# A change to a kernel

A Trainium2 kernel in raw Bass. Each change is traced through the code before it is run; then its result is given, and at the end why.

## The inputs

The reference program's inputs, by name, type and shape:

~~~text
L0_attn_x: float32 [4, 1024, 256]
L0_attn_Wqkvg: float32 [1024, 256]
L0_attn_bqkvg: float32 [1024]
L0_attn_wave_frequency: float32 [16]
L0_attn_wave_damping: float32 [16]
L0_attn_wave_phase: float32 [16]
L0_attn_field_coupling: float32 [16, 16]
L0_attn_Wout: float32 [256, 256]
L0_attn_bout: float32 [256]
L0_ffn_w_gate: float32 [704, 256]
L0_ffn_w_up: float32 [704, 256]
L0_ffn_w_down: float32 [256, 704]
L1_attn_w_qkv: float32 [256, 768]
L1_attn_w_out: float32 [256, 256]
L1_attn_b_out: float32 [256]
L1_ffn_Wr: float32 [256, 8]
L1_ffn_Wg: float32 [8, 256, 512]
L1_ffn_Wu: float32 [8, 256, 512]
L1_ffn_Wd: float32 [8, 512, 256]
L1_ffn_Sg: float32 [256, 512]
L1_ffn_Su: float32 [256, 512]
L1_ffn_Sd: float32 [512, 256]
~~~

## The kernel

This version passes the check below. Parts that the changes do not touch are left out, as marked.

~~~python
import concourse.bass as bass
from concourse import mybir
from contextlib import ExitStack
F32 = mybir.dt.float32
F32R = mybir.dt.float32r
BF16 = mybir.dt.bfloat16
U32, U16 = mybir.dt.uint32, mybir.dt.uint16
ALU = mybir.AluOpType
ACT = mybir.ActivationFunctionType
AX = mybir.AxisListType
P = 128
B, N, D = 4, 1024, 256
T = B * N
NT = T // P
TB = N // P
KD = D // P
NCH = T // 512
CH = 512
HEADS, G = 16, 512
HD = D // HEADS
LAST = G - 2
EPS = 1e-5
SCALE = D ** -0.5
TWO_PI = 6.2831850
ROUND = 12582912.0
C_ID, C_IOTA, C_CAUSAL, C_CHAN = 0, 128, 640, 896
C_HALF = 912
C_EPS = 920
C_TRI, C_ONE, C_DOWN = 928, 1056, 1184
C_END = 1192
FF = 704
FFP = 768
FT = FFP // P
E = 8
EH = 512
EW = 2 * KD * EH + EH // P * D
SLOT = 2 * EW
EARLY = 6
NE = 2 * NT + E - 1
PLACE = (0, 1, 6, 7, 4, 5, 2, 3)
NP = NT // 2
BLK = 16
BELOW_ONE = 1 - 2.0 ** -24
def wait(eng, sem, n):
    if not isinstance(n, int) or n > 0:
        eng.wait_ge(sem, n)
def live(u, first, end):
    return not isinstance(u, int) or first <= u < end
def halves(c, h):
    return c // 2 * 3 + h if isinstance(c, int) else (c - h) + (c - h) // 2 + h
def build(nc, cst, xT, x, wqkvgT, wave_cols, bias_cols, coupling_rows, woutT, bout, wgu_rows, wd_rows, wqk_T, wo_rows, bo, wr, experts, out, last=4):
    ctx = ExitStack()
    with ctx:
        place = {"at": 0, "top": 0}
        def sb(name, shape, dt=F32):
            size = 4
            for s in shape[1:]:
                size *= s
            t = nc.alloc_sbuf_tensor_at(name, shape, dt, offset=base + place["at"])
            place["at"] += (size + 31) // 32 * 32
            place["top"] = max(place["top"], place["at"])
            return t
        def sem(name):
            return ctx.enter_context(nc.semaphore(name))
        arena = ctx.enter_context(nc.sbuf_tensor("arena", [P, 206 * 1024 // 4], F32))
        base = nc.sbuf_base - 206 * 1024
        PS = ctx.enter_context(nc.psum_tensor("PS", [P, 8, 512], F32))
        X = sb("X", [P, NT, D])
        C = sb("C", [P, C_END])
        ident = C[:, C_ID:C_ID + P]
        st6 = sb("st6", [P, 8, 6])
        mv = sb("mv", [P, 8, 2])
        rstd = sb("rstd", [P, 8])
        zrow = sb("zrow", [P, D])
        kept = place["at"]
        XS = nc.dram_tensor("tokens_by_expert", [NE * P, D], F32).ap()
        YS = nc.dram_tensor("expert_outputs", [NE * P, D], F32).ap()
# ... lines 78 to 85 left out
        QG = sb("QG", [P, KD, 2, N])
        DEP = sb("DEP", [P, KD, CH])
# ... lines 88 to 103 left out
        woraw = sb("woraw", [P, KD, D])
        print("wave attention ends at", place["at"])
        place["at"] = kept
        WGh, WGl = sb("WGh", [P, 2 * KD, FFP], F32R), sb("WGl", [P, 2 * KD, FFP], F32R)
        WDh, WDl = sb("WDh", [P, FT, D], F32R), sb("WDl", [P, FT, D], F32R)
        wrow = sb("wrow", [P, 3, 2 * FFP])
        wsc, winv = sb("wsc", [P, 2 * FFP // BLK]), sb("winv", [P, 2 * FFP // BLK])
        wq1, wq2 = sb("wq1", [P, 2 * FFP]), sb("wq2", [P, 2 * FFP], BF16)
        bx, bm, bsc = sb("bx", [P, 2, 2 * D]), sb("bm", [P, 2, 2 * D], BF16), sb("bsc", [P, 2, 2 * D // BLK])
        hx, hm, hsc = sb("hx", [P, 2, 2 * FF]), sb("hm", [P, 2, 2 * FF], BF16), sb("hsc", [P, 2, 2 * FF // BLK])
        binv, hinv = sb("binv", [P, 2 * D // BLK]), sb("hinv", [P, 2 * FF // BLK])
        bq, hq = sb("bq", [P, 2 * D]), sb("hq", [P, 2, 2, FFP])
        bxh, bxl = sb("bxh", [P, 2, 2, KD, P], F32R), sb("bxl", [P, 2, 2, KD, P], F32R)
        hs, hu, hv = (sb(n, [P, 2, FF]) for n in ("hs", "hu", "hv"))
        hth, htl = sb("hth", [P, 2, FT, P], F32R), sb("htl", [P, 2, FT, P], F32R)
        bmv, brs, bnm = sb("bmv", [P, 2, 2, 2]), sb("brs", [P, 2, 2]), sb("bnm", [P, 2, 2])
        print("feed-forward ends at", place["at"])
        (ld_b, wq_a, wq_b, wt, wt_hi, wt_lo, xq_a, xq_b, xt, xt_hi, xt_lo, gu, silu, hmul, hq_a, hq_b, ht, ht_hi, ht_lo,
         down, b_sum, b_mv, b_rs, b_ln, up_, hv_used) = (sem("b_" + n) for n in (
            "ld", "wq_a", "wq_b", "wt", "wt_hi", "wt_lo", "xq_a", "xq_b", "xt", "xt_hi", "xt_lo", "gu", "silu", "hmul",
            "hq_a", "hq_b", "ht", "ht_hi", "ht_lo", "down", "sum", "mv", "rs", "ln", "up", "hv_used"))
        place["at"] = kept
        cw = sb("cw", [P, 3, KD, D])
        cwh, cwl = sb("cwh", [P, 3, KD, D], F32R), sb("cwl", [P, 3, KD, D], F32R)
        QKh, QKl = sb("QKh", [P, 2, KD, D], F32R), sb("QKl", [P, 2, KD, D], F32R)
        ob2 = sb("ob2", [P, D])
        XTh, XTl = sb("XTh", [P, 2, KD, P + CH], F32R), sb("XTl", [P, 2, KD, P + CH], F32R)
        YTh, YTl = sb("YTh", [P, 2, KD, CH], F32R), sb("YTl", [P, 2, KD, CH], F32R)
        Zh, Zl = sb("Zh", [P, 2, 5, D], F32R), sb("Zl", [P, 2, 5, D], F32R)
        xc = sb("xc", [P, 2, 4, D])
        c_xc = sem("c_xc")
        sc = sb("sc", [P, 4, D])
        sneg, ssum, sinv = (sb(n, [P, 4]) for n in ("sneg", "ssum", "sinv"))
        PTh, PTl = sb("PTh", [P, 4, D], F32R), sb("PTl", [P, 4, D], F32R)
        print("windowed attention ends at", place["at"])
# ... lines 139 to 148 left out
        gate = sb("gate", [P, 2, NT])
        of_tile = sb("of_tile", [P, NE + 1], mybir.dt.int32)
        cum_tiles = sb("cum_tiles", [P, E], mybir.dt.int32)
        heh, hel = sb("heh", [P, 2, 4, P], F32R), sb("hel", [P, 2, 4, P], F32R)
        xe = sb("xe", [P, 2, D])
        ye = sb("ye", [P, 2, D])
        print("experts end at", place["at"])
        place["at"] = kept
        dxc = sb("dxc", [P, 2, 4, D])
        DTh, DTl = sb("DTh", [P, 2, KD, CH], F32R), sb("DTl", [P, 2, KD, CH], F32R)
        Hh, Hl = sb("Hh", [P, 4, CH], F32R), sb("Hl", [P, 4, CH], F32R)
        gs, hb = sb("gs", [P, 2, EH]), sb("hb", [P, 2, EH])
        xeh, xel = sb("xeh", [P, 2, KD, P], F32R), sb("xel", [P, 2, KD, P], F32R)
        slot_at = place["at"]
        EWs = sb("EWs", [P, 2 * SLOT], F32R)
# ... lines 164 to 176 left out
        SH = sb("SH", [P, 4 * EARLY, D])
# ... lines 178 to 206 left out
        def _(sp):
# ... lines 208 to 224 left out
            if last >= 2:
                sp.wait_ge(ln_done, B)
                for i in range(2):
                    sp.dma_start(wrow[:, i], wgu_rows[:, i]).then_inc(ld_b, 16)
                sp.dma_start(wrow[:, 2], wd_rows).then_inc(ld_b, 16)
            if last >= 3:
                sp.wait_ge(b_ln, NT // 2)
                sp.dma_start(cw[:, 0:2], wqk_T).then_inc(c_ld, 16)
                sp.dma_start(cw[:, 2], wo_rows).then_inc(c_ld, 16)
                sp.dma_start(ob2[:], bo.partition_broadcast(P)).then_inc(c_ld, 16)
            if last >= 4:
                sp.dma_start(raw[:, 1], experts[E]).then_inc(d_raw, 16)
                sp.dma_start(wrr[:], wr).then_inc(d_ld, 16)
                sp.dma_start(raw[:, 0], experts[0]).then_inc(d_raws[0], 16)
                sp.wait_ge(d_shi, 1)
# ... lines 240 to 265 left out
        def _(act):
# ... lines 267 to 351 left out
            def x_high(u, par):
                act.wait_ge(xt, u + 1)
                wait(act, gu, 2 * (u - 1))
                act.activation(bxh[:, par].rearrange("p t k c -> p (t k c)"), PS[:, 4], ACT.Copy).then_inc(xt_hi, 1)
            def gate_up(t, i):
                act.wait_ge(gu, t + 1)
                wait(act, hmul, t - 1)
                act.activation(hs[:, i].rearrange("p (a c) -> p a c", a=2), PS[:, 0:2, 0:FF // 2], ACT.Silu).then_inc(silu, 1)
                act.activation(hu[:, i].rearrange("p (a c) -> p a c", a=2), PS[:, 2:4, 0:FF // 2], ACT.Copy).then_inc(up_, 1)
            def h_high(t, i):
                act.wait_ge(ht, t + 1)
                wait(act, down, t - 1)
                act.activation(hth[:, i].rearrange("p a c -> p (a c)"),
                               PS[:, 5:7].rearrange("p a c -> p (a c)")[:, 0:FFP], ACT.Copy).then_inc(ht_hi, 1)
            def normalise(v, par):
                act.wait_ge(b_rs, v + 1)
                for i in range(2):
                    last_ = act.activation(X[:, 2 * v + i], X[:, 2 * v + i], ACT.Identity, scale=brs[:, par, i:i + 1], bias=bnm[:, par, i:i + 1])
                last_.then_inc(b_ln, 1)
            def step(u, par):
                if live(u, 3, NP + 3):
                    h_high(2 * u - 5, 1)
                if live(u, 4, NP + 4):
                    normalise(u - 4, par)
                if live(u, 0, NP):
                    gate_up(2 * u, 0)
                if live(u, -1, NP - 1):
                    x_high(u + 1, 1 - par)
                if live(u, 2, NP + 2):
                    h_high(2 * u - 4, 0)
                if live(u, 0, NP):
                    gate_up(2 * u + 1, 1)
            for u in range(-1, 4):
                step(u, u % 2)
            with act.Fori(2, NP // 2 - 1) as r:
                step(2 * r, 0)
                step(2 * r + 1, 1)
            for u in range(NP - 2, NP + 4):
                step(u, u % 2)
            if last < 3:
                return
            act.wait_ge(b_ln, NT // 2)
            act.preload_act_table(ACT.Exp)
            act.wait_ge(c_ld, 48)
            act.activation(cwh[:].rearrange("p a k c -> p (a k c)"), cw[:].rearrange("p a k c -> p (a k c)"), ACT.Copy).then_inc(c_whi, 1)
            for j in range(2):
                act.wait_ge(c_wp, j + 1)
                act.activation(QKh[:, j].rearrange("p k c -> p (k c)"), PS[:, j], ACT.Copy, scale=(SCALE, 1.0)[j]).then_inc(c_whi2, 1)
            def prepare(c, h):
                act.wait_ge(c_xt, c + 1)
                act.activation(XTh[:, h, :, P:], PS[:, 0:2], ACT.Copy).then_inc(c_xhi, 1)
                if h == 1:
                    act.activation(XTh[:, 1, :, 0:P], XTh[:, 0, :, CH:].bitcast(F32), ACT.Copy).then_inc(c_xhi, 1)
                act.wait_ge(c_y, c + 1)
                act.activation(YTh[:, h], PS[:, 2:4], ACT.Copy).then_inc(c_yhi, 1)
                act.wait_ge(c_z, c + 1)
                act.activation(Zh[:, h, 1:].rearrange("p (a t) d -> p a (t d)", a=2), PS[:, 0:2], ACT.Copy).then_inc(c_zhi, 1)
                if h == 1:
                    act.activation(Zh[:, 1, 0], Zh[:, 0, 4].bitcast(F32), ACT.Copy).then_inc(c_zhi, 1)
            def attend(c, h):
                for w in range(4):
                    if w % 2 == 0:
                        act.wait_ge(c_max, 2 * c + w // 2 + 1)
                    act.activation(sc[:, w], sc[:, w], ACT.Exp, bias=sneg[:, w:w + 1], accum_out=ssum[:, w:w + 1]).then_inc(c_exp, 1)
                for w in range(2):
                    act.wait_ge(c_pt, 2 * c + w + 1)
                    wait(act, c_pv, 2 * c)
                    act.activation(PTh[:, 2 * w:2 * w + 2].rearrange("p a c -> p (a c)"), PS[:, 6 + w], ACT.Copy).then_inc(c_phi, 1)
            prepare(0, 0)
            with act.Fori(0, B - 1) as b:
                prepare(2 * b + 1, 1)
                attend(2 * b, 0)
                prepare(2 * b + 2, 0)
                attend(2 * b + 1, 1)
            if last >= 4:
                act.wait_ge(d_raw, 16)
                act.activation(SWh[:], raw[:, 1], ACT.Copy).then_inc(d_shi, 1)
                act.wait_ge(d_ld, 16)
                act.activation(wrh[:], wrr[:], ACT.Copy).then_inc(d_shi, 1)
            prepare(NCH - 1, 1)
            attend(NCH - 2, 0)
            attend(NCH - 1, 1)
            if last < 4:
                return
            def x_high(n, h, bank):
                act.wait_ge(d_xt, n + 1)
                act.activation(DTh[:, h], PS[:, bank:bank + 2], ACT.Copy).then_inc(d_xhi, 1)
# ... lines 439 to 513 left out
        def _(pool):
# ... lines 515 to 592 left out
            def step(u, par):
                if live(u, -1, NP - 1):
                    x_grid(u + 1, 1 - par)
                if live(u, 2, NP + 2):
                    h_grid(u - 2, par)
                if live(u, 0, NP):
                    hidden(u)
                if live(u, 3, NP + 3):
                    deviation(u - 3, 1 - par)
# ... lines 602 to 607 left out
                step(u, u % 2)
            if last < 3:
                return
            pool.wait_ge(b_ln, NT // 2)
            pool.memset(XTh[:, 0, :, 0:P].bitcast(F32), 0.0)
            pool.memset(XTl[:, 0, :, 0:P].bitcast(F32), 0.0).then_inc(c_bias, 1)
            pool.wait_ge(c_ld, 48)
            def bias2(c, h):
                wait(pool, c_xt, c - 1 if h else c)
                rows = X[:, bass.ds(4 * c, 4)]
                pool.tensor_tensor(xc[:, h], rows, zrow[:, :].unsqueeze(1).to_broadcast([P, 4, D]), ALU.add).then_inc(c_xc, 1)
                pool.drain()
                pool.tensor_tensor(rows, rows, ob2[:, :].unsqueeze(1).to_broadcast([P, 4, D]), ALU.add).then_inc(c_bias, 1)
            def deviation2(c):
                pool.wait_ge(c_mv, c + 1)
                pool.tensor_tensor(rstd[:, 0:4], mv[:, 0:4, 1], C[:, C_EPS:C_EPS + 4], ALU.add)
                pool.drain()
                pool.tensor_tensor(rstd[:, 0:4], rstd[:, 0:4], C[:, C_HALF:C_HALF + 4], ALU.pow).then_inc(c_rs, 1)
            bias2(0, 0)
            with pool.Fori(0, B - 1) as b:
                for h in range(2):
                    bias2(2 * b + h + 1, 1 - h)
                    deviation2(2 * b + h)
            bias2(NCH - 1, 1)
            deviation2(NCH - 2)
            deviation2(NCH - 1)
            if last < 4:
                return
            def split_expert(e):
# ... lines 637 to 687 left out
        def _(dve):
# ... lines 689 to 904 left out
            def x_low(u, par):
                dve.wait_ge(xt_hi, u + 1)
                dve.tensor_tensor(bxl[:, par].rearrange("p t k c -> p (t k c)"), PS[:, 4],
                                  bxh[:, par].rearrange("p t k c -> p (t k c)").bitcast(F32), ALU.subtract).then_inc(xt_lo, 1)
# ... lines 909 to 912 left out
            def residual(v):
                wait(dve, b_rs, v - 1)
                dve.wait_ge(down, 2 * v + 2)
                rows = X[:, bass.ds(2 * v, 2)]
                dve.tensor_tensor(rows, PS[:, 7].rearrange("p (t d) -> p t d", d=D), rows, ALU.add).then_inc(b_sum, 1)
            def statistics(v, par):
                dve.drain()
                for i in range(2):
                    dve.bn_stats(st6[:, i], X[:, 2 * v + i])
                dve.drain()
                for i in range(2):
                    last_ = dve.bn_aggr(bmv[:, par, i], st6[:, i])
                last_.then_inc(b_mv, 1)
# ... lines 926 to 947 left out
                    to_grid(*grid)
                if live(u, 3, NP + 3):
                    statistics(u - 3, 1 - par)
            for u in range(-2, 4):
                step(u, u % 2)
            with dve.Fori(2, NP // 2 - 1) as r:
                step(2 * r, 0)
                step(2 * r + 1, 1)
            for u in range(NP - 2, NP + 3):
                step(u, u % 2)
            if last < 3:
                return
            dve.wait_ge(b_ln, NP)
            dve.wait_ge(c_whi, 1)
            dve.tensor_tensor(cwl[:].rearrange("p a k c -> p (a k c)"), cw[:].rearrange("p a k c -> p (a k c)"),
                              cwh[:].rearrange("p a k c -> p (a k c)").bitcast(F32), ALU.subtract).then_inc(c_wlo, 1)
            for j in range(2):
                dve.wait_ge(c_whi2, j + 1)
                dve.scalar_tensor_tensor(QKl[:, j].rearrange("p k c -> p (k c)"), PS[:, j], (SCALE, 1.0)[j],
                                         QKh[:, j].rearrange("p k c -> p (k c)").bitcast(F32), ALU.mult, ALU.subtract).then_inc(c_wlo2, 1)
            def prepare(c, h):
                dve.wait_ge(c_xhi, halves(c, h) + 1)
                dve.tensor_tensor(XTl[:, h, :, P:], PS[:, 0:2], XTh[:, h, :, P:].bitcast(F32), ALU.subtract).then_inc(c_xlo, 1)
                if h == 1:
                    dve.tensor_copy(XTl[:, 1, :, 0:P], XTl[:, 0, :, CH:].bitcast(F32)).then_inc(c_xlo, 1)
                dve.wait_ge(c_yhi, c + 1)
                dve.tensor_tensor(YTl[:, h], PS[:, 2:4], YTh[:, h].bitcast(F32), ALU.subtract).then_inc(c_ylo, 1)
                dve.wait_ge(c_zhi, halves(c, h) + 1)
                dve.tensor_tensor(Zl[:, h, 1:].rearrange("p (a t) d -> p a (t d)", a=2), PS[:, 0:2],
                                  Zh[:, h, 1:].rearrange("p (a t) d -> p a (t d)", a=2).bitcast(F32), ALU.subtract).then_inc(c_zlo, 1)
                if h == 1:
                    dve.tensor_copy(Zl[:, 1, 0], Zl[:, 0, 4].bitcast(F32)).then_inc(c_zlo, 1)
            def attend(c, h):
                for w in range(2):
                    dve.wait_ge(c_sim, 2 * c + w + 1)
                    if w == 0:
                        wait(dve, c_pt, 2 * c)
                    dve.tensor_tensor(sc[:, 2 * w:2 * w + 2], PS[:, 4 + w].rearrange("p (a c) -> p a c", a=2),
                                      C[:, C_CAUSAL:C_CAUSAL + 2 * P].unsqueeze(1).to_broadcast([P, 2, 2 * P]), ALU.add)
                    dve.drain()
                    dve.tensor_reduce(sneg[:, 2 * w:2 * w + 2], sc[:, 2 * w:2 * w + 2], AX.X, ALU.max, negate=True).then_inc(c_max, 1)
                dve.wait_ge(c_exp, 4 * c + 4)
                dve.reciprocal(sinv[:], ssum[:])
                for w in range(2):
                    dve.wait_ge(c_phi, 2 * c + w + 1)
                    dve.tensor_tensor(PTl[:, 2 * w:2 * w + 2].rearrange("p a c -> p (a c)"), PS[:, 6 + w],
                                      PTh[:, 2 * w:2 * w + 2].rearrange("p a c -> p (a c)").bitcast(F32), ALU.subtract).then_inc(c_plo, 1)
                dve.wait_ge(c_bias, c + 2)
                for w in range(4):
                    if w % 2 == 0:
                        dve.wait_ge(c_pv, 2 * c + w // 2 + 1)
                    dve.scalar_tensor_tensor(X[:, 4 * c + w], PS[:, 4 + w // 2, (w % 2) * D:(w % 2 + 1) * D], sinv[:, w:w + 1],
                                             X[:, 4 * c + w], ALU.mult, ALU.add).then_inc(c_res, 1)
                dve.drain()
                for i in range(4):
                    dve.bn_stats(st6[:, i], X[:, 4 * c + i])
                dve.drain()
                for i in range(4):
                    last_ = dve.bn_aggr(mv[:, i], st6[:, i])
                last_.then_inc(c_mv, 1)
                dve.wait_ge(c_rs, c + 1)
                for i in range(4):
                    last_ = dve.tensor_scalar(X[:, 4 * c + i], X[:, 4 * c + i], mv[:, i, 0:1], rstd[:, i:i + 1],
                                              ALU.subtract, ALU.mult)
                last_.then_inc(c_ln, 1)
            prepare(0, 0)
            with dve.Fori(0, B - 1) as b:
                prepare(2 * b + 1, 1)
                attend(2 * b, 0)
                prepare(2 * b + 2, 0)
                attend(2 * b + 1, 1)
            if last >= 4:
                dve.wait_ge(d_shi, 2)
                dve.tensor_tensor(SWl[:], raw[:, 1], SWh[:].bitcast(F32), ALU.subtract).then_inc(d_slo, 1)
                dve.tensor_tensor(wrl[:], wrr[:], wrh[:].bitcast(F32), ALU.subtract).then_inc(d_slo, 1)
            prepare(NCH - 1, 1)
            attend(NCH - 2, 0)
            attend(NCH - 1, 1)
            if last < 4:
                return
            def copy_rows(n, c, h):
                wait(dve, d_xt, n - 1)
                dve.tensor_copy(dxc[:, h], X[:, bass.ds(4 * c, 4)]).then_inc(d_xc, 1)
            def x_low(n, h, bank):
                dve.wait_ge(d_xhi, n + 1)
                dve.tensor_tensor(DTl[:, h], PS[:, bank:bank + 2], DTh[:, h].bitcast(F32), ALU.subtract).then_inc(d_xlo, 1)
# ... lines 1034 to 1208 left out
        def _(pe):
            def three(out_, wh, wl, vh, vl, first, last_):
                pe.matmul(out_, wh, vh, start=first, stop=False)
                pe.matmul(out_, wh, vl, start=False, stop=False)
                return pe.matmul(out_, wl, vh, start=False, stop=last_)
# ... lines 1214 to 1282 left out
            def x_transpose(u):
                pe.wait_ge(xq_b, u + 1)
                wait(pe, xt_lo, u)
                for j in range(2 * KD):
                    t = pe.transpose(PS[:, 4, j * P:(j + 1) * P], bq[:, j * P:(j + 1) * P], ident)
                t.then_inc(xt, 1)
# ... lines 1289 to 1311 left out
            def step(u, par):
                if live(u, 0, NP):
                    gate_up(u, par, 0)
                if live(u, -1, NP - 1):
                    x_transpose(u + 1)
                if live(u, 3, NP + 3):
                    down_(u - 3, 1)
                if live(u, 2, NP + 2):
                    h_transpose(u - 2, par, 0)
                if live(u, 0, NP):
                    gate_up(u, par, 1)
                if live(u, 2, NP + 2):
                    down_(u - 2, 0)
                    h_transpose(u - 2, par, 1)
            for u in range(-1, 4):
                step(u, u % 2)
            with pe.Fori(2, NP // 2 - 1) as r:
                step(2 * r, 0)
                step(2 * r + 1, 1)
            for u in range(NP - 2, NP + 3):
                step(u, u % 2)
            if last < 3:
                return
            pe.wait_ge(c_wlo, 1)
            pe.wait_ge(b_sum, NP)
            for j in range(2):
                for m in range(KD):
                    for k in range(KD):
                        a = 0 if j == 0 else 1
                        r = 1 if j == 0 else 2
                        mm = three(PS[:, j, m * D:(m + 1) * D], cwh[:, a, k, m * P:(m + 1) * P], cwl[:, a, k, m * P:(m + 1) * P],
                                   cwh[:, r, k], cwl[:, r, k], k == 0, k == KD - 1)
                mm.then_inc(c_wp, 1)
            pe.wait_ge(c_wlo2, 2)
            pe.wait_ge(b_ln, NT // 2)
            pe.wait_ge(c_bias, 1)
            def prepare(c, h):
                pe.wait_ge(c_xc, c + 1)
                wait(pe, c_zlo, halves(c, h))
                for k in range(KD):
                    for w in range(4):
                        t = pe.transpose(PS[:, k, w * P:(w + 1) * P], xc[:, h, w, k * P:(k + 1) * P], ident)
                t.then_inc(c_xt, 1)
                pe.wait_ge(c_xlo, halves(c, h) + 1)
                for m in range(KD):
                    for k in range(KD):
                        mm = three(PS[:, 2 + m], QKh[:, 0, k, m * P:(m + 1) * P], QKl[:, 0, k, m * P:(m + 1) * P],
                                   XTh[:, h, k, P:], XTl[:, h, k, P:], k == 0, k == KD - 1)
                mm.then_inc(c_y, 1)
                for w in range(4):
                    for k in range(KD):
                        at = slice(P + w * P, 2 * P + w * P)
                        mm = three(PS[:, w // 2, (w % 2) * D:(w % 2 + 1) * D], XTh[:, h, k, at], XTl[:, h, k, at],
                                   QKh[:, 1, k], QKl[:, 1, k], k == 0, k == KD - 1)
                mm.then_inc(c_z, 1)
            def attend(c, h):
                pe.wait_ge(c_ylo, c + 1)
                pe.wait_ge(c_xlo, halves(c, h) + 1 + h)
                wait(pe, c_res, 4 * c)
                for w in range(4):
                    for k in range(KD):
                        mm = three(PS[:, 4 + w // 2, (w % 2) * D:(w % 2 + 1) * D], YTh[:, h, k, w * P:(w + 1) * P], YTl[:, h, k, w * P:(w + 1) * P],
                                   XTh[:, h, k, w * P:w * P + 2 * P], XTl[:, h, k, w * P:w * P + 2 * P], k == 0, k == KD - 1)
                    if w % 2:
                        mm.then_inc(c_sim, 1)
                for w in range(4):
                    pe.wait_ge(c_exp, 4 * c + w + 1)
                    wait(pe, c_plo, 2 * c)
                    for j in range(2):
                        t = pe.transpose(PS[:, 6 + w // 2, (w % 2) * D + j * P:(w % 2) * D + (j + 1) * P], sc[:, w, j * P:(j + 1) * P], ident)
                    if w % 2:
                        t.then_inc(c_pt, 1)
                pe.wait_ge(c_zlo, halves(c, h) + 1 + h)
                for w in range(4):
                    pe.wait_ge(c_plo, 2 * c + w // 2 + 1)
                    js = (1,) if h == 0 and w == 0 else (0, 1)
                    for j in js:
                        mm = three(PS[:, 4 + w // 2, (w % 2) * D:(w % 2 + 1) * D], PTh[:, w, j * P:(j + 1) * P], PTl[:, w, j * P:(j + 1) * P],
                                   Zh[:, h, w + j], Zl[:, h, w + j], j == js[0], j == 1)
                    if w % 2:
                        mm.then_inc(c_pv, 1)
            prepare(0, 0)
            with pe.Fori(0, B - 1) as b:
                prepare(2 * b + 1, 1)
                attend(2 * b, 0)
                prepare(2 * b + 2, 0)
                attend(2 * b + 1, 1)
            prepare(NCH - 1, 1)
            attend(NCH - 2, 0)
            attend(NCH - 1, 1)
            if last < 4:
                return
            pe.wait_ge(c_res, 4 * NCH)
            def x_transpose(n, h, bank):
                pe.wait_ge(d_xc, n + 1)
                wait(pe, d_xlo, n - 1 if bank or not isinstance(n, int) else n)
                for k in range(KD):
                    for w in range(4):
                        t = pe.transpose(PS[:, bank + k, w * P:(w + 1) * P], dxc[:, h, w, k * P:(k + 1) * P], ident)
                t.then_inc(d_xt, 1)
# ... lines 1412 to 1518 left out
OUT_SHAPE = (P, NT, D)
# ... lines 1520 to 1535 left out
    def by_channel(w):
        return np.ascontiguousarray(w.reshape(-1, P, w.shape[-1]).transpose(1, 0, 2))
    def expert(g, u, d):
        return np.concatenate([by_channel(w).reshape(P, -1) for w in (g, u, d)], 1)
# ... lines 1540 to 1565 left out
def unlayout(y):
    return y.transpose(1, 0, 2).reshape(B, N, D)
def kernel(**inputs):
# ... lines 1569 to 1573 left out
    args = [nc.dram_tensor(name, a.shape, mybir.dt.from_np(a.dtype), kind="ExternalInput").ap() for name, a in arrays.items()]
    y = nc.dram_tensor("y", OUT_SHAPE, F32, kind="ExternalOutput").ap()
# ... lines 1576 to 1579 left out
~~~

## The check

Each version is built for the chip and then run in the instruction-level simulator with its race detector on. The run must end, and the outputs must be finite and agree with the reference within bounds. A version can fail by a data race, a semaphore race, a deadlock, NaN or inf, wrong values, a read of memory that it has not written, or a refusal by the build. The simulator fills memory that was never written with NaN and refuses most reads of bytes that still belong to an earlier tile.

## Change 1, to the kernel above

~~~diff
--- before.py
+++ after.py
@@ -39,6 +39,7 @@
 NE = 2 * NT + E - 1
 PLACE = (0, 1, 6, 7, 4, 5, 2, 3)
 NP = NT // 2
+TOP = 141 * 1024
 BLK = 16
 BELOW_ONE = 1 - 2.0 ** -24
 def wait(eng, sem, n):
@@ -104,34 +105,43 @@
         woraw = sb("woraw", [P, KD, D])
         print("wave attention ends at", place["at"])
         place["at"] = kept
+        place["at"] = kept + 32 * 1024
         WGh, WGl = sb("WGh", [P, 2 * KD, FFP], F32R), sb("WGl", [P, 2 * KD, FFP], F32R)
         WDh, WDl = sb("WDh", [P, FT, D], F32R), sb("WDl", [P, FT, D], F32R)
-        wrow = sb("wrow", [P, 3, 2 * FFP])
-        wsc, winv = sb("wsc", [P, 2 * FFP // BLK]), sb("winv", [P, 2 * FFP // BLK])
-        wq1, wq2 = sb("wq1", [P, 2 * FFP]), sb("wq2", [P, 2 * FFP], BF16)
         bx, bm, bsc = sb("bx", [P, 2, 2 * D]), sb("bm", [P, 2, 2 * D], BF16), sb("bsc", [P, 2, 2 * D // BLK])
         hx, hm, hsc = sb("hx", [P, 2, 2 * FF]), sb("hm", [P, 2, 2 * FF], BF16), sb("hsc", [P, 2, 2 * FF // BLK])
         binv, hinv = sb("binv", [P, 2 * D // BLK]), sb("hinv", [P, 2 * FF // BLK])
         bq, hq = sb("bq", [P, 2 * D]), sb("hq", [P, 2, 2, FFP])
         bxh, bxl = sb("bxh", [P, 2, 2, KD, P], F32R), sb("bxl", [P, 2, 2, KD, P], F32R)
+        bmv, brs, bnm = sb("bmv", [P, 2, 2, 2]), sb("brs", [P, 2, 2]), sb("bnm", [P, 2, 2])
+        print("feed-forward ends at", place["at"])
+        ffn_end = place["at"]
+        place["at"] = kept
+        wrow = sb("wrow", [P, 3, 2 * FFP])
+        wsc, winv = sb("wsc", [P, 2 * FFP // BLK]), sb("winv", [P, 2 * FFP // BLK])
+        wq1, wq2 = sb("wq1", [P, 2 * FFP]), sb("wq2", [P, 2 * FFP], BF16)
+        place["at"] = kept
         hs, hu, hv = (sb(n, [P, 2, FF]) for n in ("hs", "hu", "hv"))
         hth, htl = sb("hth", [P, 2, FT, P], F32R), sb("htl", [P, 2, FT, P], F32R)
-        bmv, brs, bnm = sb("bmv", [P, 2, 2, 2]), sb("brs", [P, 2, 2]), sb("bnm", [P, 2, 2])
-        print("feed-forward ends at", place["at"])
+        place["at"] = ffn_end
         (ld_b, wq_a, wq_b, wt, wt_hi, wt_lo, xq_a, xq_b, xt, xt_hi, xt_lo, gu, silu, hmul, hq_a, hq_b, ht, ht_hi, ht_lo,
          down, b_sum, b_mv, b_rs, b_ln, up_, hv_used) = (sem("b_" + n) for n in (
             "ld", "wq_a", "wq_b", "wt", "wt_hi", "wt_lo", "xq_a", "xq_b", "xt", "xt_hi", "xt_lo", "gu", "silu", "hmul",
             "hq_a", "hq_b", "ht", "ht_hi", "ht_lo", "down", "sum", "mv", "rs", "ln", "up", "hv_used"))
-        place["at"] = kept
+        assert place["at"] <= kept + TOP
+        place["at"] = kept + TOP
         cw = sb("cw", [P, 3, KD, D])
         cwh, cwl = sb("cwh", [P, 3, KD, D], F32R), sb("cwl", [P, 3, KD, D], F32R)
         QKh, QKl = sb("QKh", [P, 2, KD, D], F32R), sb("QKl", [P, 2, KD, D], F32R)
         ob2 = sb("ob2", [P, D])
+        print("weights of the windowed attention end at", place["at"])
+        place["at"] = kept
         XTh, XTl = sb("XTh", [P, 2, KD, P + CH], F32R), sb("XTl", [P, 2, KD, P + CH], F32R)
         YTh, YTl = sb("YTh", [P, 2, KD, CH], F32R), sb("YTl", [P, 2, KD, CH], F32R)
         Zh, Zl = sb("Zh", [P, 2, 5, D], F32R), sb("Zl", [P, 2, 5, D], F32R)
         xc = sb("xc", [P, 2, 4, D])
         c_xc = sem("c_xc")
+        cmv, crs, cnm = sb("cmv", [P, 2, 4, 2]), sb("crs", [P, 2, 4]), sb("cnm", [P, 2, 4])
         sc = sb("sc", [P, 4, D])
         sneg, ssum, sinv = (sb(n, [P, 4]) for n in ("sneg", "ssum", "sinv"))
         PTh, PTl = sb("PTh", [P, 4, D], F32R), sb("PTl", [P, 4, D], F32R)
@@ -149,15 +159,15 @@
         gate = sb("gate", [P, 2, NT])
         of_tile = sb("of_tile", [P, NE + 1], mybir.dt.int32)
         cum_tiles = sb("cum_tiles", [P, E], mybir.dt.int32)
-        heh, hel = sb("heh", [P, 2, 4, P], F32R), sb("hel", [P, 2, 4, P], F32R)
         xe = sb("xe", [P, 2, D])
         ye = sb("ye", [P, 2, D])
+        Hh, Hl = sb("Hh", [P, 4, CH], F32R), sb("Hl", [P, 4, CH], F32R)
+        gs, hb = sb("gs", [P, 2, EH]), sb("hb", [P, 2, EH])
+        heh, hel = sb("heh", [P, 2, 4, P], F32R), sb("hel", [P, 2, 4, P], F32R)
         print("experts end at", place["at"])
         place["at"] = kept
         dxc = sb("dxc", [P, 2, 4, D])
         DTh, DTl = sb("DTh", [P, 2, KD, CH], F32R), sb("DTl", [P, 2, KD, CH], F32R)
-        Hh, Hl = sb("Hh", [P, 4, CH], F32R), sb("Hl", [P, 4, CH], F32R)
-        gs, hb = sb("gs", [P, 2, EH]), sb("hb", [P, 2, EH])
         xeh, xel = sb("xeh", [P, 2, KD, P], F32R), sb("xel", [P, 2, KD, P], F32R)
         slot_at = place["at"]
         EWs = sb("EWs", [P, 2 * SLOT], F32R)
@@ -228,11 +238,11 @@
                     sp.dma_start(wrow[:, i], wgu_rows[:, i]).then_inc(ld_b, 16)
                 sp.dma_start(wrow[:, 2], wd_rows).then_inc(ld_b, 16)
             if last >= 3:
-                sp.wait_ge(b_ln, NT // 2)
                 sp.dma_start(cw[:, 0:2], wqk_T).then_inc(c_ld, 16)
                 sp.dma_start(cw[:, 2], wo_rows).then_inc(c_ld, 16)
                 sp.dma_start(ob2[:], bo.partition_broadcast(P)).then_inc(c_ld, 16)
             if last >= 4:
+                sp.wait_ge(b_ln, NP)
                 sp.dma_start(raw[:, 1], experts[E]).then_inc(d_raw, 16)
                 sp.dma_start(wrr[:], wr).then_inc(d_ld, 16)
                 sp.dma_start(raw[:, 0], experts[0]).then_inc(d_raws[0], 16)
@@ -381,6 +391,11 @@
                     h_high(2 * u - 4, 0)
                 if live(u, 0, NP):
                     gate_up(2 * u + 1, 1)
+            act.wait_ge(c_ld, 48)
+            act.activation(cwh[:].rearrange("p a k c -> p (a k c)"), cw[:].rearrange("p a k c -> p (a k c)"), ACT.Copy).then_inc(c_whi, 1)
+            for j in range(2):
+                act.wait_ge(c_wp, j + 1)
+                act.activation(QKh[:, j].rearrange("p k c -> p (k c)"), PS[:, j], ACT.Copy, scale=(SCALE, 1.0)[j]).then_inc(c_whi2, 1)
             for u in range(-1, 4):
                 step(u, u % 2)
             with act.Fori(2, NP // 2 - 1) as r:
@@ -390,47 +405,63 @@
                 step(u, u % 2)
             if last < 3:
                 return
-            act.wait_ge(b_ln, NT // 2)
             act.preload_act_table(ACT.Exp)
-            act.wait_ge(c_ld, 48)
-            act.activation(cwh[:].rearrange("p a k c -> p (a k c)"), cw[:].rearrange("p a k c -> p (a k c)"), ACT.Copy).then_inc(c_whi, 1)
-            for j in range(2):
-                act.wait_ge(c_wp, j + 1)
-                act.activation(QKh[:, j].rearrange("p k c -> p (k c)"), PS[:, j], ACT.Copy, scale=(SCALE, 1.0)[j]).then_inc(c_whi2, 1)
-            def prepare(c, h):
+            def x_high(c, h):
                 act.wait_ge(c_xt, c + 1)
+                wait(act, c_sim, 2 * c - 2)
                 act.activation(XTh[:, h, :, P:], PS[:, 0:2], ACT.Copy).then_inc(c_xhi, 1)
                 if h == 1:
                     act.activation(XTh[:, 1, :, 0:P], XTh[:, 0, :, CH:].bitcast(F32), ACT.Copy).then_inc(c_xhi, 1)
+            def y_high(c, h):
                 act.wait_ge(c_y, c + 1)
                 act.activation(YTh[:, h], PS[:, 2:4], ACT.Copy).then_inc(c_yhi, 1)
+            def z_high(c, h):
                 act.wait_ge(c_z, c + 1)
+                wait(act, c_pv, 2 * c - 2)
                 act.activation(Zh[:, h, 1:].rearrange("p (a t) d -> p a (t d)", a=2), PS[:, 0:2], ACT.Copy).then_inc(c_zhi, 1)
                 if h == 1:
                     act.activation(Zh[:, 1, 0], Zh[:, 0, 4].bitcast(F32), ACT.Copy).then_inc(c_zhi, 1)
-            def attend(c, h):
-                for w in range(4):
-                    if w % 2 == 0:
-                        act.wait_ge(c_max, 2 * c + w // 2 + 1)
+            def exponentials(c, j):
+                act.wait_ge(c_max, 2 * c + j + 1)
+                for w in (2 * j, 2 * j + 1):
                     act.activation(sc[:, w], sc[:, w], ACT.Exp, bias=sneg[:, w:w + 1], accum_out=ssum[:, w:w + 1]).then_inc(c_exp, 1)
-                for w in range(2):
-                    act.wait_ge(c_pt, 2 * c + w + 1)
+            def p_high(c):
+                for j in range(2):
+                    act.wait_ge(c_pt, 2 * c + j + 1)
                     wait(act, c_pv, 2 * c)
-                    act.activation(PTh[:, 2 * w:2 * w + 2].rearrange("p a c -> p (a c)"), PS[:, 6 + w], ACT.Copy).then_inc(c_phi, 1)
-            prepare(0, 0)
-            with act.Fori(0, B - 1) as b:
-                prepare(2 * b + 1, 1)
-                attend(2 * b, 0)
-                prepare(2 * b + 2, 0)
-                attend(2 * b + 1, 1)
+                    act.activation(PTh[:, 2 * j:2 * j + 2].rearrange("p a c -> p (a c)"), PS[:, 6 + j], ACT.Copy).then_inc(c_phi, 1)
+            def normalise(c, h):
+                act.wait_ge(c_rs, c + 1)
+                for i in range(4):
+                    last_ = act.activation(X[:, 4 * c + i], X[:, 4 * c + i], ACT.Identity, scale=crs[:, h, i:i + 1], bias=cnm[:, h, i:i + 1])
+                last_.then_inc(c_ln, 1)
+            def step(c, h):
+                if live(c, 0, NCH):
+                    exponentials(c, 0)
+                if live(c, -2, NCH - 2):
+                    x_high(c + 2, h)
+                if live(c, 0, NCH):
+                    exponentials(c, 1)
+                if live(c, -1, NCH - 1):
+                    y_high(c + 1, 1 - h)
+                if live(c, 0, NCH):
+                    p_high(c)
+                if live(c, -1, NCH - 1):
+                    z_high(c + 1, 1 - h)
+                if live(c, 1, NCH + 1):
+                    normalise(c - 1, 1 - h)
+            for c in range(-2, 2):
+                step(c, c % 2)
+            with act.Fori(1, B - 1) as b:
+                for h in range(2):
+                    step(2 * b + h, h)
             if last >= 4:
                 act.wait_ge(d_raw, 16)
                 act.activation(SWh[:], raw[:, 1], ACT.Copy).then_inc(d_shi, 1)
                 act.wait_ge(d_ld, 16)
                 act.activation(wrh[:], wrr[:], ACT.Copy).then_inc(d_shi, 1)
-            prepare(NCH - 1, 1)
-            attend(NCH - 2, 0)
-            attend(NCH - 1, 1)
+            for c in range(NCH - 2, NCH + 1):
+                step(c, c % 2)
             if last < 4:
                 return
             def x_high(n, h, bank):
@@ -608,29 +639,37 @@
                 step(u, u % 2)
             if last < 3:
                 return
-            pool.wait_ge(b_ln, NT // 2)
+            pool.wait_ge(b_ln, NP)
             pool.memset(XTh[:, 0, :, 0:P].bitcast(F32), 0.0)
             pool.memset(XTl[:, 0, :, 0:P].bitcast(F32), 0.0).then_inc(c_bias, 1)
             pool.wait_ge(c_ld, 48)
-            def bias2(c, h):
-                wait(pool, c_xt, c - 1 if h else c)
+            def copy_rows(c, h):
+                wait(pool, c_xt, c - 1)
                 rows = X[:, bass.ds(4 * c, 4)]
                 pool.tensor_tensor(xc[:, h], rows, zrow[:, :].unsqueeze(1).to_broadcast([P, 4, D]), ALU.add).then_inc(c_xc, 1)
                 pool.drain()
                 pool.tensor_tensor(rows, rows, ob2[:, :].unsqueeze(1).to_broadcast([P, 4, D]), ALU.add).then_inc(c_bias, 1)
-            def deviation2(c):
+            def deviation2(c, h):
                 pool.wait_ge(c_mv, c + 1)
-                pool.tensor_tensor(rstd[:, 0:4], mv[:, 0:4, 1], C[:, C_EPS:C_EPS + 4], ALU.add)
+                wait(pool, c_ln, c - 1)
+                pool.tensor_tensor(crs[:, h], cmv[:, h, :, 1], C[:, C_EPS:C_EPS + 4], ALU.add)
+                pool.tensor_tensor(cnm[:, h], zrow[:, 0:4], cmv[:, h, :, 0], ALU.subtract)
                 pool.drain()
-                pool.tensor_tensor(rstd[:, 0:4], rstd[:, 0:4], C[:, C_HALF:C_HALF + 4], ALU.pow).then_inc(c_rs, 1)
-            bias2(0, 0)
-            with pool.Fori(0, B - 1) as b:
+                pool.tensor_tensor(crs[:, h], crs[:, h], C[:, C_HALF:C_HALF + 4], ALU.pow)
+                pool.drain()
+                pool.tensor_tensor(cnm[:, h], cnm[:, h], crs[:, h], ALU.mult).then_inc(c_rs, 1)
+            def step(c, h):
+                if live(c, -2, NCH - 2):
+                    copy_rows(c + 2, h)
+                if live(c, 1, NCH + 1):
+                    deviation2(c - 1, 1 - h)
+            for c in range(-2, 2):
+                step(c, c % 2)
+            with pool.Fori(1, B - 1) as b:
                 for h in range(2):
-                    bias2(2 * b + h + 1, 1 - h)
-                    deviation2(2 * b + h)
-            bias2(NCH - 1, 1)
-            deviation2(NCH - 2)
-            deviation2(NCH - 1)
+                    step(2 * b + h, h)
+            for c in range(NCH - 2, NCH + 1):
+                step(c, c % 2)
             if last < 4:
                 return
             def split_expert(e):
@@ -948,6 +987,13 @@
                     to_grid(*grid)
                 if live(u, 3, NP + 3):
                     statistics(u - 3, 1 - par)
+            dve.wait_ge(c_whi, 1)
+            dve.tensor_tensor(cwl[:].rearrange("p a k c -> p (a k c)"), cw[:].rearrange("p a k c -> p (a k c)"),
+                              cwh[:].rearrange("p a k c -> p (a k c)").bitcast(F32), ALU.subtract).then_inc(c_wlo, 1)
+            for j in range(2):
+                dve.wait_ge(c_whi2, j + 1)
+                dve.scalar_tensor_tensor(QKl[:, j].rearrange("p k c -> p (k c)"), PS[:, j], (SCALE, 1.0)[j],
+                                         QKh[:, j].rearrange("p k c -> p (k c)").bitcast(F32), ALU.mult, ALU.subtract).then_inc(c_wlo2, 1)
             for u in range(-2, 4):
                 step(u, u % 2)
             with dve.Fori(2, NP // 2 - 1) as r:
@@ -957,27 +1003,28 @@
                 step(u, u % 2)
             if last < 3:
                 return
-            dve.wait_ge(b_ln, NP)
-            dve.wait_ge(c_whi, 1)
-            dve.tensor_tensor(cwl[:].rearrange("p a k c -> p (a k c)"), cw[:].rearrange("p a k c -> p (a k c)"),
-                              cwh[:].rearrange("p a k c -> p (a k c)").bitcast(F32), ALU.subtract).then_inc(c_wlo, 1)
-            for j in range(2):
-                dve.wait_ge(c_whi2, j + 1)
-                dve.scalar_tensor_tensor(QKl[:, j].rearrange("p k c -> p (k c)"), PS[:, j], (SCALE, 1.0)[j],
-                                         QKh[:, j].rearrange("p k c -> p (k c)").bitcast(F32), ALU.mult, ALU.subtract).then_inc(c_wlo2, 1)
-            def prepare(c, h):
+            def x_low(c, h):
                 dve.wait_ge(c_xhi, halves(c, h) + 1)
                 dve.tensor_tensor(XTl[:, h, :, P:], PS[:, 0:2], XTh[:, h, :, P:].bitcast(F32), ALU.subtract).then_inc(c_xlo, 1)
                 if h == 1:
                     dve.tensor_copy(XTl[:, 1, :, 0:P], XTl[:, 0, :, CH:].bitcast(F32)).then_inc(c_xlo, 1)
+            def y_low(c, h):
                 dve.wait_ge(c_yhi, c + 1)
                 dve.tensor_tensor(YTl[:, h], PS[:, 2:4], YTh[:, h].bitcast(F32), ALU.subtract).then_inc(c_ylo, 1)
+            def z_low(c, h):
                 dve.wait_ge(c_zhi, halves(c, h) + 1)
                 dve.tensor_tensor(Zl[:, h, 1:].rearrange("p (a t) d -> p a (t d)", a=2), PS[:, 0:2],
                                   Zh[:, h, 1:].rearrange("p (a t) d -> p a (t d)", a=2).bitcast(F32), ALU.subtract).then_inc(c_zlo, 1)
                 if h == 1:
                     dve.tensor_copy(Zl[:, 1, 0], Zl[:, 0, 4].bitcast(F32)).then_inc(c_zlo, 1)
-            def attend(c, h):
+            def residual(c):
+                dve.wait_ge(c_bias, c + 2)
+                for w in range(4):
+                    if w % 2 == 0:
+                        dve.wait_ge(c_pv, 2 * c + w // 2 + 1)
+                    dve.scalar_tensor_tensor(X[:, 4 * c + w], PS[:, 2 + w // 2, (w % 2) * D:(w % 2 + 1) * D], sinv[:, w:w + 1],
+                                             X[:, 4 * c + w], ALU.mult, ALU.add).then_inc(c_res, 1)
+            def masked(c):
                 for w in range(2):
                     dve.wait_ge(c_sim, 2 * c + w + 1)
                     if w == 0:
@@ -986,43 +1033,49 @@
                                       C[:, C_CAUSAL:C_CAUSAL + 2 * P].unsqueeze(1).to_broadcast([P, 2, 2 * P]), ALU.add)
                     dve.drain()
                     dve.tensor_reduce(sneg[:, 2 * w:2 * w + 2], sc[:, 2 * w:2 * w + 2], AX.X, ALU.max, negate=True).then_inc(c_max, 1)
+            def p_low(c):
                 dve.wait_ge(c_exp, 4 * c + 4)
                 dve.reciprocal(sinv[:], ssum[:])
                 for w in range(2):
                     dve.wait_ge(c_phi, 2 * c + w + 1)
                     dve.tensor_tensor(PTl[:, 2 * w:2 * w + 2].rearrange("p a c -> p (a c)"), PS[:, 6 + w],
                                       PTh[:, 2 * w:2 * w + 2].rearrange("p a c -> p (a c)").bitcast(F32), ALU.subtract).then_inc(c_plo, 1)
-                dve.wait_ge(c_bias, c + 2)
-                for w in range(4):
-                    if w % 2 == 0:
-                        dve.wait_ge(c_pv, 2 * c + w // 2 + 1)
-                    dve.scalar_tensor_tensor(X[:, 4 * c + w], PS[:, 4 + w // 2, (w % 2) * D:(w % 2 + 1) * D], sinv[:, w:w + 1],
-                                             X[:, 4 * c + w], ALU.mult, ALU.add).then_inc(c_res, 1)
-                dve.drain()
+            def statistics(c, h):
                 for i in range(4):
                     dve.bn_stats(st6[:, i], X[:, 4 * c + i])
                 dve.drain()
                 for i in range(4):
-                    last_ = dve.bn_aggr(mv[:, i], st6[:, i])
+                    last_ = dve.bn_aggr(cmv[:, h, i], st6[:, i])
                 last_.then_inc(c_mv, 1)
-                dve.wait_ge(c_rs, c + 1)
-                for i in range(4):
-                    last_ = dve.tensor_scalar(X[:, 4 * c + i], X[:, 4 * c + i], mv[:, i, 0:1], rstd[:, i:i + 1],
-                                              ALU.subtract, ALU.mult)
-                last_.then_inc(c_ln, 1)
-            prepare(0, 0)
-            with dve.Fori(0, B - 1) as b:
-                prepare(2 * b + 1, 1)
-                attend(2 * b, 0)
-                prepare(2 * b + 2, 0)
-                attend(2 * b + 1, 1)
+            def step(c, h):
+                if live(c, 1, NCH + 1):
+                    wait(dve, c_rs, c - 2)
+                    residual(c - 1)
+                if live(c, 0, NCH):
+                    masked(c)
+                else:
+                    dve.drain()
+                if live(c, 1, NCH + 1):
+                    statistics(c - 1, 1 - h)
+                if live(c, -2, NCH - 2):
+                    x_low(c + 2, h)
+                if live(c, -1, NCH - 1):
+                    y_low(c + 1, 1 - h)
+                if live(c, 0, NCH):
+                    p_low(c)
+                if live(c, -1, NCH - 1):
+                    z_low(c + 1, 1 - h)
+            for c in range(-2, 2):
+                step(c, c % 2)
+            with dve.Fori(1, B - 1) as b:
+                for h in range(2):
+                    step(2 * b + h, h)
             if last >= 4:
                 dve.wait_ge(d_shi, 2)
                 dve.tensor_tensor(SWl[:], raw[:, 1], SWh[:].bitcast(F32), ALU.subtract).then_inc(d_slo, 1)
                 dve.tensor_tensor(wrl[:], wrr[:], wrh[:].bitcast(F32), ALU.subtract).then_inc(d_slo, 1)
-            prepare(NCH - 1, 1)
-            attend(NCH - 2, 0)
-            attend(NCH - 1, 1)
+            for c in range(NCH - 2, NCH + 1):
+                step(c, c % 2)
             if last < 4:
                 return
             def copy_rows(n, c, h):
@@ -1323,6 +1376,16 @@
                 if live(u, 2, NP + 2):
                     down_(u - 2, 0)
                     h_transpose(u - 2, par, 1)
+            pe.wait_ge(c_wlo, 1)
+            for j in range(2):
+                for m in range(KD):
+                    for k in range(KD):
+                        a = 0 if j == 0 else 1
+                        r = 1 if j == 0 else 2
+                        mm = three(PS[:, j, m * D:(m + 1) * D], cwh[:, a, k, m * P:(m + 1) * P], cwl[:, a, k, m * P:(m + 1) * P],
+                                   cwh[:, r, k], cwl[:, r, k], k == 0, k == KD - 1)
+                mm.then_inc(c_wp, 1)
+            pe.wait_ge(c_wlo2, 2)
             for u in range(-1, 4):
                 step(u, u % 2)
             with pe.Fori(2, NP // 2 - 1) as r:
@@ -1332,48 +1395,44 @@
                 step(u, u % 2)
             if last < 3:
                 return
-            pe.wait_ge(c_wlo, 1)
-            pe.wait_ge(b_sum, NP)
-            for j in range(2):
-                for m in range(KD):
-                    for k in range(KD):
-                        a = 0 if j == 0 else 1
-                        r = 1 if j == 0 else 2
-                        mm = three(PS[:, j, m * D:(m + 1) * D], cwh[:, a, k, m * P:(m + 1) * P], cwl[:, a, k, m * P:(m + 1) * P],
-                                   cwh[:, r, k], cwl[:, r, k], k == 0, k == KD - 1)
-                mm.then_inc(c_wp, 1)
-            pe.wait_ge(c_wlo2, 2)
-            pe.wait_ge(b_ln, NT // 2)
+            pe.wait_ge(b_ln, NP)
             pe.wait_ge(c_bias, 1)
-            def prepare(c, h):
+            def x_transpose(c, h):
                 pe.wait_ge(c_xc, c + 1)
-                wait(pe, c_zlo, halves(c, h))
+                wait(pe, c_zlo, halves(c - 1, 1 - h))
                 for k in range(KD):
                     for w in range(4):
                         t = pe.transpose(PS[:, k, w * P:(w + 1) * P], xc[:, h, w, k * P:(k + 1) * P], ident)
                 t.then_inc(c_xt, 1)
+            def queries(c, h):
                 pe.wait_ge(c_xlo, halves(c, h) + 1)
+                wait(pe, c_res, 4 * (c - 1))
                 for m in range(KD):
                     for k in range(KD):
                         mm = three(PS[:, 2 + m], QKh[:, 0, k, m * P:(m + 1) * P], QKl[:, 0, k, m * P:(m + 1) * P],
                                    XTh[:, h, k, P:], XTl[:, h, k, P:], k == 0, k == KD - 1)
                 mm.then_inc(c_y, 1)
+            def values(c, h):
+                if not isinstance(c, int) or c + 1 < NCH:
+                    pe.wait_ge(c_xlo, halves(c + 1, 1 - h) + 1)
                 for w in range(4):
                     for k in range(KD):
                         at = slice(P + w * P, 2 * P + w * P)
                         mm = three(PS[:, w // 2, (w % 2) * D:(w % 2 + 1) * D], XTh[:, h, k, at], XTl[:, h, k, at],
                                    QKh[:, 1, k], QKl[:, 1, k], k == 0, k == KD - 1)
                 mm.then_inc(c_z, 1)
-            def attend(c, h):
+            def scores(c, h):
                 pe.wait_ge(c_ylo, c + 1)
                 pe.wait_ge(c_xlo, halves(c, h) + 1 + h)
-                wait(pe, c_res, 4 * c)
                 for w in range(4):
+                    if w % 2 == 0:
+                        wait(pe, c_max, 2 * c - 1 + w // 2)
                     for k in range(KD):
                         mm = three(PS[:, 4 + w // 2, (w % 2) * D:(w % 2 + 1) * D], YTh[:, h, k, w * P:(w + 1) * P], YTl[:, h, k, w * P:(w + 1) * P],
                                    XTh[:, h, k, w * P:w * P + 2 * P], XTl[:, h, k, w * P:w * P + 2 * P], k == 0, k == KD - 1)
                     if w % 2:
                         mm.then_inc(c_sim, 1)
+            def p_transpose(c):
                 for w in range(4):
                     pe.wait_ge(c_exp, 4 * c + w + 1)
                     wait(pe, c_plo, 2 * c)
@@ -1381,24 +1440,38 @@
                         t = pe.transpose(PS[:, 6 + w // 2, (w % 2) * D + j * P:(w % 2) * D + (j + 1) * P], sc[:, w, j * P:(j + 1) * P], ident)
                     if w % 2:
                         t.then_inc(c_pt, 1)
+            def outputs(c, h):
                 pe.wait_ge(c_zlo, halves(c, h) + 1 + h)
+                if not isinstance(c, int) or c + 1 < NCH:
+                    pe.wait_ge(c_ylo, c + 2)
                 for w in range(4):
                     pe.wait_ge(c_plo, 2 * c + w // 2 + 1)
                     js = (1,) if h == 0 and w == 0 else (0, 1)
                     for j in js:
-                        mm = three(PS[:, 4 + w // 2, (w % 2) * D:(w % 2 + 1) * D], PTh[:, w, j * P:(j + 1) * P], PTl[:, w, j * P:(j + 1) * P],
+                        mm = three(PS[:, 2 + w // 2, (w % 2) * D:(w % 2 + 1) * D], PTh[:, w, j * P:(j + 1) * P], PTl[:, w, j * P:(j + 1) * P],
                                    Zh[:, h, w + j], Zl[:, h, w + j], j == js[0], j == 1)
                     if w % 2:
                         mm.then_inc(c_pv, 1)
-            prepare(0, 0)
-            with pe.Fori(0, B - 1) as b:
-                prepare(2 * b + 1, 1)
-                attend(2 * b, 0)
-                prepare(2 * b + 2, 0)
-                attend(2 * b + 1, 1)
-            prepare(NCH - 1, 1)
-            attend(NCH - 2, 0)
-            attend(NCH - 1, 1)
+            def step(c, h):
+                if live(c, 0, NCH):
+                    scores(c, h)
+                if live(c, -2, NCH - 2):
+                    x_transpose(c + 2, h)
+                if live(c, -1, NCH - 1):
+                    queries(c + 1, 1 - h)
+                if live(c, 0, NCH):
+                    p_transpose(c)
+                if live(c, -1, NCH - 1):
+                    values(c + 1, 1 - h)
+                if live(c, 0, NCH):
+                    outputs(c, h)
+            for c in range(-2, 2):
+                step(c, c % 2)
+            with pe.Fori(1, B - 1) as b:
+                for h in range(2):
+                    step(2 * b + h, h)
+            for c in range(NCH - 2, NCH):
+                step(c, c % 2)
             if last < 4:
                 return
             pe.wait_ge(c_res, 4 * NCH)
~~~

### Trace

1. Hunks, in order.
- `TOP = 141 * 1024` is new.
- Feed-forward buffers move to `kept + 32 * 1024`. `wrow`..`wq2` and `hs`..`htl` share the 32 KiB at `kept`.
- `cw`, `cwh`, `cwl`, `QKh`, `QKl`, `ob2` go to `kept + TOP`. `XTh` onward starts at `kept`, with new `cmv`, `crs`, `cnm`.
- `Hh`, `Hl`, `gs`, `hb`, `heh`, `hel` end the experts region.
- SP loads `cw` without `b_ln`; `raw` now waits `b_ln` >= NP.
- ACT, DVE and PE form the QK weights before the feed-forward loop, in banks 0 and 1 (`c_whi`, `c_wlo`, `c_wp`, `c_whi2`, `c_wlo2`).
- Windowed attention becomes `step(c, h)` pipelines on ACT, Pool, DVE and PE; attention outputs move from banks 4-5 to 2-3; normalising moves to ACT.

2. Space. X is 32768 bytes, C 4768, st6 192, mv 64, rstd 32, zrow 1024, so `kept` = 38848. `kept + TOP` = 183232. The weights take 3·6144 + 2·4096 + 1024 = 27648, ending at 210880 against the arena's 210944: it fits by 64 bytes. Feed-forward ends at `kept` + 32768 + 83968 = `kept` + 116736, below TOP, so the assert holds. The shared 32 KiB holds 28416 bytes of weight scratch or 29184 bytes of `hs`..`htl`. Windowed attention ends at `kept` + 78048, clear of QK and `ob2`. The experts region shrinks by 27520 and grows by 24576, so it still fits. Lines 139 to 148 are left out, so the exact start of `raw` and its relation to `EWs` cannot be settled.

3. Does the early `cw` load hit live wave-attention bytes? It follows `sp.wait_ge(ln_done, B)` on SP, as `wrow` does, and `act.wait_ge(c_ld, 48)` carries that order to `cwh`. On the printed lines this is ordered. The weight preparation that would share `wrow` with `hs` is left out.

4. QK weights in banks 0 and 1. PE writes after `c_wlo` >= 1; ACT reads bank j after `c_wp` >= j+1; DVE after `c_whi2` >= j+1; the feed-forward steps follow `pe.wait_ge(c_wlo2, 2)`. The chain has no cycle, and both readers are done before gate and up work can reuse the banks.

5. Steady state of banks 0 and 1, at c = 2. PE `x_transpose(4)` follows `values(2)`, run in step 1. It waits `halves(3, 1)` = 4 on `c_zlo`: `z_low(0)` gives 1, `z_low(1)` 2, `z_low(2)` 1, which is exactly through chunk 2. `values(3)` then waits `c_xlo` >= `halves(4, 0) + 1` = 7, and `x_low(4)` makes the seventh increment. Both reuses are covered. In registers, b = 1, h = 0: C-1 = 3, h' = 1 gives (3-1) + 1 + 1 = 4, the same.

6. Banks 2 and 3. `queries(c+1)` waits `c_res` >= 4c, so `residual(c-1)` has read the old outputs. `outputs(c)` waits `c_ylo` >= c+2, so `y_low(c+1)` has read the queries, and `c_yhi` precedes it. Covered; for c = 7 no `queries(8)` exists.

7. Banks 4 to 7. `scores(c)` waits `c_max` 2c-1 for bank 4 and 2c for bank 5: `masked(c-1)` has drained its reads. `p_transpose(c)` waits `c_plo` >= 2c. `masked(c)` overwrites `sc` after `c_pt` >= 2c. These counts match.

8. Last trip. In step 6 `x_transpose(8)` is not live, so its `c_zlo` wait is missing before `values(7)`. Can `values(7)` overwrite `values(6)` unread? PE first runs `p_transpose(6)`, which waits `c_exp` >= 25; that needs `c_max` >= 13 from `masked(6)`, which DVE issues after `z_low(6)`. As the Trainium skill's PSUM page says, ScalarE and VectorE queues are strict FIFO, and `masked` holds a drain before its increment. Closed.

9. First trips, where the steady neighbours are missing. PE step(-2) runs only `x_transpose(0, 0)`: transposes into `PS[:, k, ...]`, k = 0, 1, with `c_xt` becoming 1. PE step(-1) skips `scores` and starts with `x_transpose(1, 1)`, again into banks 0 and 1. The readers of the first result are ACT `XTh[:, h, :, P:], PS[:, 0:2]` and DVE `XTl[:, h, :, P:], PS[:, 0:2]`. What holds PE until they are done?
- `wait(pe, c_zlo, halves(c - 1, 1 - h))` with c = 1 is `halves(0, 0)` = 0, and `wait` emits nothing for an int of 0. No `values(-1)` exists to supply the order used in step 5.
- `pe.wait_ge(c_xc, c + 1)` asks for 2. Pool's `copy_rows(1, 1)` has `wait(pool, c_xt, c - 1)` = 0, again nothing. Pool therefore reaches `c_xc` = 2 without hearing from ACT, DVE or PE.
- `pe.wait_ge(c_xlo, halves(c, h) + 1)` for `queries(0, 0)` would wait for `x_low(0)`, but it is issued after `x_transpose(1)`.

10. Could another path order them? ACT `x_high(0)` waits only `c_xt` >= 1; DVE `x_low(0)` waits `c_xhi` >= 1. Neither increments anything that PE or Pool waits on before `x_transpose(1)`. `c_bias` >= 1 comes from Pool's memset. Nothing therefore orders the chunk-1 writes after the chunk-0 reads. Pool's two extra elementwise instructions may delay PE long enough for the reads to finish in time, but that is timing, not an order. The PSUM page states that a TensorE write and a ScalarE or VectorE access to one bank and quadrant at once is a collision, which the hardware does not arbitrate.

11. Remaining places. `cmv[:, h]` is rewritten two chunks later, after DVE waits `c_rs` >= c-2 in its local numbering, which covers the previous `deviation2` of that slot. `crs` and `cnm` are guarded by `c_ln` >= c-1, and both Pool dependencies have drains. `XTh` slot reuse waits `c_sim` >= 2c-2, `Zh` reuse `c_pv` >= 2c-2. ACT's `scale` and `bias` are legal `[P, 1]` operands. DVE's later `copy_rows` reads X now normalised by ACT; waits beyond line 1033 are left out, so this one stays open.

12. Weighing. The arena fits, no cyclic wait was found, and the loop's interior and tail counts close. The missing order is in the prologue: `x_transpose(1)` reuses banks 0 and 1 with no wait for `x_high(0)` and `x_low(0)`, so the pair is unordered on every schedule even if the numbers survive. It is met at the very start of windowed attention, before the open expert-stage questions. The forecast is a data race on PSUM banks 0 and 1.

Verdict before the run: it fails with a data race (chance of passing: 6 in 100).

### Result

The version failed with a data race.

~~~text
PsumBankConflict: PSUM bank conflict (core 0): PE WRITE(PS) and the earlier Activation READ(PS) both use PSUM bank 0, partitions 0-31, and nothing orders them: the earlier instruction is Activation instruction #281 and engine PE is only synchronized with Activation instructions through #280.
Prior Instruction I-890 : ACT Activation wait:S[c_xt]>=1 out=[dt.float32r@XTh_133_set+128:[[2560, 128], [640, 2], [1, 512]]] in=[dt.float32@PS_set:[[4096, 128], [1, 1024]], 0, 1, 0] func=ActivationFunctionType.Copy  update:S[c_xhi]++1
Current Instruction I-6007 :  PE Matmult wait:S[c_xc]>=2 out=[dt.float32@PS_set:[[4096, 128], [1, 128]]] in=[dt.float32@C_50_set:[[1192, 128], [1, 128]], dt.float32@xc_139_set+1024:[[2048, 128], [1, 128]]] start_tensor_calc=True stop_tensor_calc=True is_transpose=True tile_size=(128, 128) tile_position=(0, 0) 
~~~

## Trying a fix

Step 9 found it: I-6007, with `c_xc` >= 2, is the first transpose of `x_transpose(1, 1)`; I-890 (#281) is `x_high(0)` reading `PS[:, 0:2]`. PE needs `c_xlo` >= 1, which covers `x_low(0)` and, through `c_xhi`, I-890; a `c_xhi` wait would leave DVE unordered.

~~~diff
--- before.py
+++ after.py
@@ -1401,4 +1401,6 @@
                 pe.wait_ge(c_xc, c + 1)
                 wait(pe, c_zlo, halves(c - 1, 1 - h))
+                if isinstance(c, int) and c == 1:
+                    pe.wait_ge(c_xlo, 1)
                 for k in range(KD):
                     for w in range(4):
~~~

`x_low(0)` makes the first `c_xlo` increment after waiting for `x_high(0)`, so both readers of banks 0 and 1 precede chunk 1. Neither needs anything later than `x_transpose(0)`, so no cycle arises. The next increment follows this wait, so the count is safe. Later reuses keep their `c_zlo` and `c_xlo` waits. The main risk is the left-out expert code: its reads of X after ACT's `normalise`, and the placement of `raw`. Passing is likely. Chance of passing: 79 in 100.

The patched version passed the check.

The pass confirms that the first reuse of banks 0 and 1 was the only fault the check met; the patched version was not run on a chip. The wait cures it, since both readers must finish first. It gives up only the overlap of chunk 1's transposes with chunk 0's two reads, and the steady pipeline is unchanged.

## Why change 1 failed

The Trainium skill's PSUM page gives the deciding rule: the hardware does not arbitrate a TensorE write against a ScalarE or VectorE access to one bank and quadrant. Before the change, `prepare(1, 1)` waited `c_zlo` >= `halves(1, 1)` = 1, an increment that DVE makes with its subtraction into `Zl` in `prepare(0, 0)`. That subtraction comes after both reads of chunk 0's transposes. On a chip the run could end with the collision error and wrong data; not run.

The trace in hindsight. Steps 9 and 10 decided it: the zero-valued wait at c = 1, and no other path from ACT or DVE to PE.

Step 9's "Pool therefore reaches `c_xc` = 2 without hearing from ACT, DVE or PE" is too wide: Pool earlier passes `pool.wait_ge(b_ln, NP)`, an ACT increment. The true fact is that it hears nothing of `x_high(0)` or `x_low(0)`.

Step 2 counted the BF16 buffers `bm`, `hm` and `wq2` at 2 bytes an element, but `sb` starts from `size = 4` whatever the dtype. Feed-forward therefore ends at `kept` + 32768 + 91648 = `kept` + 124416, and the weight scratch takes 31488 bytes; both still fit, so the step's conclusion stands.

Step 2's placement of `raw`, step 3's weight preparation and step 11's later `copy_rows` rested on left-out lines. The patched version's pass shows that those doubts raise no failure in the simulator.

To carry over. When a loop is turned into a software pipeline with a deeper prologue, evaluate each buffer-reuse wait at the first chunks: in this kernel's `wait`, an int count that comes to 0 or less emits no wait, and the stage that ordered the reuse in steady state may not be live there.
